# DLRM tower: gather pair products in one fp32 staging buffer shared by Scalar and Vector, split them into hi/lo afterwards, and reorder the tile pipeline

A Trainium2 kernel in raw Bass, reviewed for correctness before it was run.

## The reference

~~~python
import numpy as np
import jax
import jax.numpy as jnp
def _softmax(x, axis=-1):
    return jax.nn.softmax(x, axis=axis)
def _gelu(x):
    return jax.nn.gelu(x, approximate=True)
def _silu(x):
    return jax.nn.silu(x)
def _sigmoid(x):
    return jax.nn.sigmoid(x)
def _layernorm(x, axis=-1, eps=1e-05):
    m = jnp.mean(x, axis=axis, keepdims=True)
    v = jnp.var(x, axis=axis, keepdims=True)
    return (x - m) / jnp.sqrt(v + eps)
def _scatter_add(tgt, idx, src, axis=0):
    return tgt.at[idx].add(src)
def _segment_sum(src, seg, n):
    return jax.ops.segment_sum(src, seg, n)
kernel_name = 'mk_dlrm_tower_d1_rec_r8_9e8956'
def setup_inputs(seed: int=0):
    np.random.seed(seed)
    _w = jnp.asarray
    def _rec_inputs():
        import jax
        import jax.numpy as jnp
        _tk = jax.random.key(seed)
        dense_ctx = jax.random.normal(jax.random.fold_in(_tk, 190), (512, 16), jnp.float32)
        ids = jnp.stack([jax.random.randint(jax.random.fold_in(_tk, 200 + f), (512,), 0, v, jnp.int32) for f, v in enumerate([1000, 1000, 125000, 1250, 1000, 12500, 1250, 1250, 1000, 12500, 1000, 1250, 1250, 1250, 1000, 1000, 1000, 1000, 12500, 12500, 1000, 1250, 1250, 1250, 12500, 12500, 1000])], axis=1)
        tbl_0 = 0.05 * jax.random.normal(jax.random.fold_in(_tk, 500 + 0), (1000, 128), jnp.float32)
        tbl_1 = 0.05 * jax.random.normal(jax.random.fold_in(_tk, 500 + 1), (1000, 128), jnp.float32)
        tbl_2 = 0.05 * jax.random.normal(jax.random.fold_in(_tk, 500 + 2), (125000, 128), jnp.float32)
        tbl_3 = 0.05 * jax.random.normal(jax.random.fold_in(_tk, 500 + 3), (1250, 128), jnp.float32)
        tbl_4 = 0.05 * jax.random.normal(jax.random.fold_in(_tk, 500 + 4), (1000, 128), jnp.float32)
        tbl_5 = 0.05 * jax.random.normal(jax.random.fold_in(_tk, 500 + 5), (12500, 128), jnp.float32)
        tbl_6 = 0.05 * jax.random.normal(jax.random.fold_in(_tk, 500 + 6), (1250, 128), jnp.float32)
        tbl_7 = 0.05 * jax.random.normal(jax.random.fold_in(_tk, 500 + 7), (1250, 128), jnp.float32)
        tbl_8 = 0.05 * jax.random.normal(jax.random.fold_in(_tk, 500 + 8), (1000, 128), jnp.float32)
        tbl_9 = 0.05 * jax.random.normal(jax.random.fold_in(_tk, 500 + 9), (12500, 128), jnp.float32)
        tbl_10 = 0.05 * jax.random.normal(jax.random.fold_in(_tk, 500 + 10), (1000, 128), jnp.float32)
        tbl_11 = 0.05 * jax.random.normal(jax.random.fold_in(_tk, 500 + 11), (1250, 128), jnp.float32)
        tbl_12 = 0.05 * jax.random.normal(jax.random.fold_in(_tk, 500 + 12), (1250, 128), jnp.float32)
        tbl_13 = 0.05 * jax.random.normal(jax.random.fold_in(_tk, 500 + 13), (1250, 128), jnp.float32)
        tbl_14 = 0.05 * jax.random.normal(jax.random.fold_in(_tk, 500 + 14), (1000, 128), jnp.float32)
        tbl_15 = 0.05 * jax.random.normal(jax.random.fold_in(_tk, 500 + 15), (1000, 128), jnp.float32)
        tbl_16 = 0.05 * jax.random.normal(jax.random.fold_in(_tk, 500 + 16), (1000, 128), jnp.float32)
        tbl_17 = 0.05 * jax.random.normal(jax.random.fold_in(_tk, 500 + 17), (1000, 128), jnp.float32)
        tbl_18 = 0.05 * jax.random.normal(jax.random.fold_in(_tk, 500 + 18), (12500, 128), jnp.float32)
        tbl_19 = 0.05 * jax.random.normal(jax.random.fold_in(_tk, 500 + 19), (12500, 128), jnp.float32)
        tbl_20 = 0.05 * jax.random.normal(jax.random.fold_in(_tk, 500 + 20), (1000, 128), jnp.float32)
        tbl_21 = 0.05 * jax.random.normal(jax.random.fold_in(_tk, 500 + 21), (1250, 128), jnp.float32)
        tbl_22 = 0.05 * jax.random.normal(jax.random.fold_in(_tk, 500 + 22), (1250, 128), jnp.float32)
        tbl_23 = 0.05 * jax.random.normal(jax.random.fold_in(_tk, 500 + 23), (1250, 128), jnp.float32)
        tbl_24 = 0.05 * jax.random.normal(jax.random.fold_in(_tk, 500 + 24), (12500, 128), jnp.float32)
        tbl_25 = 0.05 * jax.random.normal(jax.random.fold_in(_tk, 500 + 25), (12500, 128), jnp.float32)
        tbl_26 = 0.05 * jax.random.normal(jax.random.fold_in(_tk, 500 + 26), (1000, 128), jnp.float32)
        _rk = jax.random.fold_in(_tk, 7)
        W_top1 = 0.0161733 * jax.random.normal(jax.random.fold_in(_tk, 801), (3823, 512), jnp.float32)
        W_top2 = 0.0441942 * jax.random.normal(jax.random.fold_in(_tk, 802), (512, 256), jnp.float32)
        W_top3 = 0.0625 * jax.random.normal(jax.random.fold_in(_tk, 803), (256, 1), jnp.float32)
        b_top1 = jnp.zeros((512,), jnp.float32)
        b_top2 = jnp.zeros((256,), jnp.float32)
        return (dense_ctx, ids, tbl_0, tbl_1, tbl_2, tbl_3, tbl_4, tbl_5, tbl_6, tbl_7, tbl_8, tbl_9, tbl_10, tbl_11, tbl_12, tbl_13, tbl_14, tbl_15, tbl_16, tbl_17, tbl_18, tbl_19, tbl_20, tbl_21, tbl_22, tbl_23, tbl_24, tbl_25, tbl_26, W_top1, b_top1, W_top2, b_top2, W_top3)
    dense_ctx, ids, tbl_0, tbl_1, tbl_2, tbl_3, tbl_4, tbl_5, tbl_6, tbl_7, tbl_8, tbl_9, tbl_10, tbl_11, tbl_12, tbl_13, tbl_14, tbl_15, tbl_16, tbl_17, tbl_18, tbl_19, tbl_20, tbl_21, tbl_22, tbl_23, tbl_24, tbl_25, tbl_26, W_top1, b_top1, W_top2, b_top2, W_top3 = _rec_inputs()
    def _L0_rec_setup():
        import jax, jax.numpy as jnp
        import numpy as np
        NUM_FEATURES = 27
        FEATURE_DIM = 128
        BATCH = 2048
        _TRIU_I, _TRIU_J = np.triu_indices(NUM_FEATURES, k=1)
        key = jax.random.key(seed)
        embeddings = jax.random.normal(key, (BATCH, NUM_FEATURES, FEATURE_DIM), dtype=jnp.float32)
        return {'embeddings': embeddings}
    _L0_rec_all = _L0_rec_setup()
    _L0_rec_in = {k: v for k, v in _L0_rec_all.items() if k in ()}
    del _L0_rec_all
    return {'dense_ctx': dense_ctx, 'ids': ids, 'tbl_0': tbl_0, 'tbl_1': tbl_1, 'tbl_2': tbl_2, 'tbl_3': tbl_3, 'tbl_4': tbl_4, 'tbl_5': tbl_5, 'tbl_6': tbl_6, 'tbl_7': tbl_7, 'tbl_8': tbl_8, 'tbl_9': tbl_9, 'tbl_10': tbl_10, 'tbl_11': tbl_11, 'tbl_12': tbl_12, 'tbl_13': tbl_13, 'tbl_14': tbl_14, 'tbl_15': tbl_15, 'tbl_16': tbl_16, 'tbl_17': tbl_17, 'tbl_18': tbl_18, 'tbl_19': tbl_19, 'tbl_20': tbl_20, 'tbl_21': tbl_21, 'tbl_22': tbl_22, 'tbl_23': tbl_23, 'tbl_24': tbl_24, 'tbl_25': tbl_25, 'tbl_26': tbl_26, 'W_top1': W_top1, 'b_top1': b_top1, 'W_top2': W_top2, 'b_top2': b_top2, 'W_top3': W_top3}
def reference(dense_ctx, ids, tbl_0, tbl_1, tbl_2, tbl_3, tbl_4, tbl_5, tbl_6, tbl_7, tbl_8, tbl_9, tbl_10, tbl_11, tbl_12, tbl_13, tbl_14, tbl_15, tbl_16, tbl_17, tbl_18, tbl_19, tbl_20, tbl_21, tbl_22, tbl_23, tbl_24, tbl_25, tbl_26, W_top1, b_top1, W_top2, b_top2, W_top3):
    import jax
    import jax.numpy as jnp
    def _L0_rec_ref(embeddings):
        import jax, jax.numpy as jnp
        import numpy as np
        NUM_FEATURES = 27
        FEATURE_DIM = 128
        BATCH = 2048
        _TRIU_I, _TRIU_J = np.triu_indices(NUM_FEATURES, k=1)
        B = embeddings.shape[0]
        interactions = jnp.einsum('bfd,bgd->bfg', embeddings, embeddings)
        flat_interactions = interactions[:, _TRIU_I, _TRIU_J]
        flat_embeddings = embeddings.reshape(B, -1)
        return jnp.concatenate([flat_embeddings, flat_interactions], axis=1)
    e = jnp.stack([tbl_0[ids[:, 0]], tbl_1[ids[:, 1]], tbl_2[ids[:, 2]], tbl_3[ids[:, 3]], tbl_4[ids[:, 4]], tbl_5[ids[:, 5]], tbl_6[ids[:, 6]], tbl_7[ids[:, 7]], tbl_8[ids[:, 8]], tbl_9[ids[:, 9]], tbl_10[ids[:, 10]], tbl_11[ids[:, 11]], tbl_12[ids[:, 12]], tbl_13[ids[:, 13]], tbl_14[ids[:, 14]], tbl_15[ids[:, 15]], tbl_16[ids[:, 16]], tbl_17[ids[:, 17]], tbl_18[ids[:, 18]], tbl_19[ids[:, 19]], tbl_20[ids[:, 20]], tbl_21[ids[:, 21]], tbl_22[ids[:, 22]], tbl_23[ids[:, 23]], tbl_24[ids[:, 24]], tbl_25[ids[:, 25]], tbl_26[ids[:, 26]]], axis=1)
    z = _L0_rec_ref(e)
    z = z.reshape(z.shape[0], -1)
    h = jnp.concatenate([z, dense_ctx], axis=1)
    h = jnp.maximum(h @ W_top1 + b_top1, 0.0)
    h = jnp.maximum(h @ W_top2 + b_top2, 0.0)
    y = h @ W_top3
    return y
_drawn_inputs = setup_inputs
def setup_inputs(seed=0):
    import zlib
    import numpy as np
    out = dict(_drawn_inputs(seed))
    spreads = {'b_top1': (0.0, 0.1), 'b_top2': (0.0, 0.1)}
    factors = {}
    for name, (base, spread) in spreads.items():
        noise = np.random.default_rng([zlib.crc32(name.encode()), seed]).standard_normal(out[name].shape)
        drawn = base * np.exp(spread * noise) if base else spread * noise
        out[name] = jnp.asarray(drawn.astype(out[name].dtype))
    for name, factor in factors.items():
        out[name] = (out[name] * factor).astype(out[name].dtype)
    return out
~~~

## The kernel before

This version passed the check below.

~~~python
import concourse.bass as bass
from concourse import mybir
from contextlib import ExitStack
def dlrm_tower(nc, dense_ctx, ids, tables, W_top1, b_top1, W_top2, b_top2, W_top3, y_out):
    f32, f32r, i32 = mybir.dt.float32, mybir.dt.float32r, mybir.dt.int32
    ALU = mybir.AluOpType
    ACT = mybir.ActivationFunctionType
    P = 128
    B, F = ids.shape
    D = tables[0].shape[1]
    CTX = dense_ctx.shape[1]
    H1, H2 = W_top2.shape
    NT = B // P
    QF = 4
    NQ = -(-F // QF)
    RING = 14
    SPG = 4
    ROWS = P // SPG
    FM = F + F % 2
    NG = P // SPG
    GP = 8
    PG = NG // GP
    GSTEP = 256
    CI = -(-(F + 1) // 4)
    CTX_AT = 3 * ROWS
    STAGE = 10
    PER_DMA = 2
    PAIR0 = F * D
    CTX0 = PAIR0 + F * (F - 1) // 2
    HC = H1 // P
    MC = H2 // P
    assert B == NT * P and D == P and CTX < ROWS and H1 == 512 and F == 4 * CI - 1 and F <= ROWS
    def pair_row(f):
        return PAIR0 + f * (F - 1) - f * (f - 1) // 2
    def place(f):
        return divmod(f, CI)
    def quad_features(q):
        return range(QF * q, min(QF * q + QF, F))
    ctx = ExitStack()
    with ctx:
        def sb(name, shape, dt):
            return ctx.enter_context(nc.sbuf_tensor(name, shape, dt))
        def sem(name):
            return ctx.enter_context(nc.semaphore(name))
        w_hi = sb("w_hi", [P, F, H1], f32r)
        w_lo = sb("w_lo", [P, F, H1], f32r)
        w_pairs = sb("w_pairs", [P, CI, H1], f32)
        e = sb("e", [P, 2, 2, P, ROWS], f32r)
        wp = e[:, 0, :, :, :].rearrange("p h b f -> p h (b f)")[:, :, 0:CI * H1].rearrange(
            "p h (c n) -> p h c n", n=H1)
        x_hi = sb("x_hi", [P, CI, P], f32r)
        x_lo = sb("x_lo", [P, CI, P], f32r)
        rows = sb("rows", [P, RING, D], f32)
        stage = sb("stage", [P, STAGE, H1], f32)
        h1 = stage[:, 0, :]
        h1T = stage[:, 0, :].rearrange("p (c b) -> p c b", c=HC)
        h2T = stage[:, 0, 0:MC * P].rearrange("p (m b) -> p m b", m=MC)
        y_row = stage[0:1, 0, MC * P:MC * P + P]
        w2 = stage[:, 1:3, :].rearrange("p a (c n) -> p (a c) n", n=H2)
        y = stage[:, 3:10, :].rearrange("p a n -> p (a n)").rearrange("p (g m) -> p g m", m=SPG * FM)
        ids_sb = sb("ids_sb", [P, NT, F], i32)
        ctx_sb = sb("ctx_sb", [P, NT, CTX], f32)
        b2 = sb("b2", [P, MC], f32)
        w3 = sb("w3", [P, MC], f32)
        ident = sb("ident", [P, P], f32)
        h1_ps = [ctx.enter_context(nc.psum_tensor(f"h1_ps{i}", [P, H1], f32)) for i in range(2)]
        tp_ps = [ctx.enter_context(nc.psum_tensor(f"tp_ps{i}", [P, QF, P], f32)) for i in range(2)]
        gram_ps = ctx.enter_context(nc.psum_tensor("gram_ps", [P, 4 * 512], f32))
        h1T_ps = gram_ps[:, 0:1024].rearrange("p (h n) -> p h n", h=2)[:, :, 0:HC // 2 * P]
        h2_ps = gram_ps[:, 1024:2048].rearrange("p (m n) -> p m n", m=MC)[:, :, 0:P]
        y_ps = gram_ps[0:1, 1024 + P:1024 + 2 * P]
        ids0_loaded = sem("ids0_loaded")
        ids_loaded = sem("ids_loaded")
        ctx_loaded = sem("ctx_loaded")
        ident_zeroed = sem("ident_zeroed")
        ident_ready = sem("ident_ready")
        pads_ready = sem("pads_ready")
        rows_landed = [sem(f"rows_landed{i}") for i in range(RING)]
        w_landed = [sem(f"w_landed{i}") for i in range(STAGE // PER_DMA)]
        pairs_zeroed = sem("pairs_zeroed")
        pairs_loaded = sem("pairs_loaded")
        w_hi_ready = sem("w_hi_ready")
        w_lo_ready = sem("w_lo_ready")
        small_loaded = sem("small_loaded")
        transposed = sem("transposed")
        e_hi_ready = sem("e_hi_ready")
        e_lo_ready = sem("e_lo_ready")
        gram_done = sem("gram_done")
        e_used = sem("e_used")
        half_a_ready = sem("half_a_ready")
        y_sum_ready = sem("y_sum_ready")
        x_hi_ready = sem("x_hi_ready")
        x_lo_ready = sem("x_lo_ready")
        wp_hi_ready = sem("wp_hi_ready")
        wp_lo_ready = sem("wp_lo_ready")
        h1_done = sem("h1_done")
        h1_ready = sem("h1_ready")
        h1_transposed = sem("h1_transposed")
        h1T_dve_ready = sem("h1T_dve_ready")
        h1T_act_ready = sem("h1T_act_ready")
        h2_done = sem("h2_done")
        h2_act_ready = sem("h2_act_ready")
        h2_dve_ready = sem("h2_dve_ready")
        y_done = sem("y_done")
        y_ready = sem("y_ready")
        y_stored = sem("y_stored")
        def tile_e(part, t, f0, f1):
            return e[:, min(t, 1), part, :, f0:f1].rearrange("p b f -> p f b")
        def w_sem(c):
            return w_landed[c % STAGE // PER_DMA]
        def w_count(c):
            return 16 * (c // STAGE + 1)
        def gram_view(part, b):
            banks = gram_ps[:, part % 2 * PG * GSTEP:(part % 2 + 1) * PG * GSTEP]
            return banks.rearrange("p (g m) -> p g m", m=GSTEP)[:, :, b * SPG * FM:(b + 1) * SPG * FM]
        def moves(x, half, s):
            gs = slice(half * NG // 2, (half + 1) * NG // 2)
            for q in range(4):
                n = min(CI, F - CI * q)
                to = x[ROWS * q:ROWS * q + F, 0:n, :].rearrange("p c (g s) -> p c g s", s=SPG)
                at = s * FM + CI * q
                yield to[:, :, gs, s], y[ROWS * s:ROWS * s + F, gs, at:at + n].rearrange("p g c -> p c g")
        def pair_weight_loads():
            for f in range(F - 1):
                q, c = place(f)
                yield w_pairs[ROWS * q + f + 1:ROWS * q + F, c, :], W_top1[pair_row(f):pair_row(f) + F - 1 - f, :]
            for q in range(4):
                f = 0
                while f < min(CI * (q + 1), F) - 1:
                    g0, g1 = max(CI * q, f + 1), min(CI * (q + 1), F)
                    c = place(g0)[1]
                    at = pair_row(f) + g0 - f - 1
                    if f + 1 < g0 and f + 2 < CI * q + 1:
                        step = pair_row(f + 1) - pair_row(f) - 1
                        src = W_top1[at:at + 2 * step, :].rearrange("(a c) n -> a c n", a=2)[:, 0:g1 - g0, :]
                        yield w_pairs[ROWS * q + f:ROWS * q + f + 2, c:c + g1 - g0, :], src
                        f += 2
                    else:
                        src = W_top1[at:at + g1 - g0, :].rearrange("(a c) n -> a c n", a=1)
                        yield w_pairs[ROWS * q + f:ROWS * q + f + 1, c:c + g1 - g0, :], src
                        f += 1
            yield w_pairs[CTX_AT:CTX_AT + CTX, CI - 1, :], W_top1[CTX0:CTX0 + CTX, :]
            yield w_pairs[CTX_AT + CTX:CTX_AT + CTX + 1, CI - 1, :], b_top1.rearrange("(a n) -> a n", a=1)
        X_STEPS = [("sum", part) for part in range(5)]
        for s in range(3):
            X_STEPS += [("move", (0, s)), ("sum", 5 + s)]
        X_STEPS += [("move", (0, 3))] + [("move", (1, s)) for s in range(SPG)]
        N_PAIR_LOADS = len(list(pair_weight_loads()))
        block = ctx.enter_context(nc.Block())
        @block.sync
        def _(sp):
            ids_v = ids.rearrange("(t p) f -> p t f", p=P)
            sp.dma_start(ids_sb[:, 0, :], ids_v[:, 0, :]).then_inc(ids0_loaded, 16)
            pair_loads = list(pair_weight_loads())
            n_pair_loads = len(pair_loads)
            for c in range(0, F, PER_DMA):
                n = min(PER_DMA, F - c)
                if c >= STAGE:
                    sp.wait_ge(w_lo_ready, c + n - STAGE)
                elif c >= 4:
                    sp.wait_ge(rows_landed[c - 4], 16)
                sp.dma_start(stage[:, c % STAGE:c % STAGE + n, :],
                             W_top1[c * D:(c + n) * D, :].rearrange("(c p) n -> p c n", p=P)).then_inc(w_sem(c), 16)
                if c == 0:
                    sp.dma_start(ids_sb[:, 1:NT, :], ids_v[:, 1:NT, :]).then_inc(ids_loaded, 16)
                    sp.dma_start(ctx_sb[:, :, :], dense_ctx.rearrange("(t p) f -> p t f", p=P)).then_inc(ctx_loaded, 16)
                if c >= STAGE - PER_DMA:
                    if c == STAGE - PER_DMA:
                        sp.wait_ge(pairs_zeroed, 1)
                    for _ in range(3):
                        dst, src = pair_loads.pop(0)
                        sp.dma_start(dst, src).then_inc(pairs_loaded, 16)
            for dst, src in pair_loads:
                sp.dma_start(dst, src).then_inc(pairs_loaded, 16)
            assert n_pair_loads == N_PAIR_LOADS
            sp.wait_ge(w_lo_ready, F)
            sp.dma_start(w2, W_top2.rearrange("(c p) n -> p c n", p=P)).then_inc(small_loaded, 16)
            with nc.allow_non_contiguous_dma(reason="256 values"):
                sp.dma_start(b2[:, :], b_top2.rearrange("(m p) -> p m", p=P)).then_inc(small_loaded, 16)
                sp.dma_start(w3[:, :], W_top3.rearrange("(m p) o -> p (m o)", p=P)).then_inc(small_loaded, 16)
            for t in range(NT):
                sp.wait_ge(y_ready, t + 1)
                sp.dma_start(y_out[t * P:(t + 1) * P, :].rearrange("p o -> o p"), y_row).then_inc(y_stored, 16)
            sp.wait_ge(y_stored, 16 * NT)
        @block.gpsimd
        def _(pool):
            nc.gpsimd.memset(ident[:, :], 0.0).then_inc(ident_zeroed, 1)
            pool.wait_ge(ident_zeroed, 1)
            nc.gpsimd.affine_select(out=ident[:, :], in_=ident[:, :], compare_op=ALU.not_equal, fill=1.0,
                                    base=0, pattern=[[-1, P]], channel_multiplier=1).then_inc(ident_ready, 1)
            for k in range(NT * NQ):
                t, q = divmod(k, NQ)
                if k == 0:
                    pool.wait_ge(ids0_loaded, 16)
                if k == NQ:
                    pool.wait_ge(ids_loaded, 16)
                for f in quad_features(q):
                    n = t * F + f
                    if n >= RING:
                        old_t, old_f = divmod(n - RING, F)
                        pool.wait_ge(transposed, old_t * NQ + old_f // QF + 1)
                    nc.gpsimd.indirect_dma_start(
                        rows[:, n % RING, :], None, tables[f],
                        bass.IndirectOffsetOnAxis(ids_sb[:, t, f:f + 1], 0)).then_inc(rows_landed[n % RING], 16)
        @block.scalar
        def _(act):
            def split_w(c):
                act.wait_ge(w_sem(c), w_count(c))
                nc.scalar.activation(w_hi[:, c, :], stage[:, c % STAGE, :], ACT.Copy).then_inc(w_hi_ready, 1)
            def split_e(t, q):
                k = t * NQ + q
                fs = quad_features(q)
                if t == 0:
                    for c in fs:
                        split_w(c)
                if t >= 2:
                    act.wait_ge(e_used, k - NQ + 1)
                    if q == 0:
                        act.wait_ge(gram_done, GP * t)
                act.wait_ge(transposed, k + 1)
                last = nc.scalar.activation(tile_e(0, t, fs[0], fs[-1] + 1), tp_ps[k % 2][:, 0:len(fs), :], ACT.Copy)
                if q == NQ - 1:
                    if t == 0:
                        act.wait_ge(pads_ready, 7)
                    else:
                        act.wait_ge(h1_done, t)
                    last = nc.scalar.activation(x_hi[CTX_AT:CTX_AT + CTX, CI - 1, :],
                                                tp_ps[k % 2][0:CTX, QF - 1, :], ACT.Copy)
                last.then_inc(e_hi_ready, 1)
            def half_a(t, part):
                act.wait_ge(gram_done, GP * t + part + 1)
                if part == 0 and t == 0:
                    act.wait_ge(w_lo_ready, F)
                if part == 0 and t >= 1:
                    act.wait_ge(x_lo_ready, 2 * SPG * t)
                nc.scalar.activation(y[:, part * PG:(part + 1) * PG, :], gram_view(part, 0), ACT.Copy,
                                     scale=0.5).then_inc(half_a_ready, 1)
            def move_x(t, half, s):
                act.wait_ge(y_sum_ready, GP * t + GP // 2 * (half + 1))
                if t >= 1:
                    act.wait_ge(h1_done, t)
                for dst, src in moves(x_hi, half, s):
                    last = nc.scalar.activation(dst, src, ACT.Copy)
                last.then_inc(x_hi_ready, 1)
            def make_x(t, steps):
                for kind, which in steps:
                    if kind == "sum":
                        half_a(t, which)
                    else:
                        move_x(t, *which)
            def split_wp():
                act.wait_ge(gram_done, GP)
                act.wait_ge(e_used, NQ)
                act.wait_ge(pairs_loaded, 16 * N_PAIR_LOADS)
                for c in range(CI):
                    nc.scalar.activation(wp[:, 0, c, :], w_pairs[:, c, :], ACT.Copy).then_inc(wp_hi_ready, 1)
            def relu_h1(t):
                act.wait_ge(h1_done, t + 1)
                if t == 0:
                    act.wait_ge(w_lo_ready, F)
                else:
                    act.wait_ge(y_stored, 16 * t)
                for half in range(2):
                    cols = slice(half * H1 // 2, (half + 1) * H1 // 2)
                    nc.scalar.activation(h1[:, cols], h1_ps[t % 2][:, cols], ACT.Relu).then_inc(h1_ready, 1)
            def copy_h1T(t):
                act.wait_ge(h1_transposed, 2 * t + 2)
                nc.scalar.activation(h1T[:, HC // 2:HC, :].rearrange("p c b -> p (c b)"), h1T_ps[:, 1, :],
                                     ACT.Copy).then_inc(h1T_act_ready, 1)
            def relu_h2(t):
                act.wait_ge(h2_done, t + 1)
                if t == 0:
                    act.wait_ge(small_loaded, 48)
                nc.scalar.activation(h2T[:, 0, :], h2_ps[:, 0, :], ACT.Relu, bias=b2[:, 0:1]).then_inc(h2_act_ready, 1)
            for q in range(NQ):
                split_e(0, q)
            split_e(1, 0)
            make_x(0, X_STEPS[0:4])
            split_e(1, 1)
            make_x(0, X_STEPS[4:8])
            split_e(1, 2)
            make_x(0, X_STEPS[8:])
            split_e(1, 3)
            split_wp()
            split_e(1, 4)
            relu_h1(0)
            split_e(1, 5)
            copy_h1T(0)
            relu_h2(0)
            split_e(1, 6)
            make_x(1, X_STEPS)
            for t in range(2, NT):
                split_e(t, 0)
                split_e(t, 1)
                relu_h1(t - 1)
                split_e(t, 2)
                copy_h1T(t - 1)
                split_e(t, 3)
                relu_h2(t - 1)
                split_e(t, 4)
                split_e(t, 5)
                split_e(t, 6)
                make_x(t, X_STEPS)
            relu_h1(NT - 1)
            copy_h1T(NT - 1)
            relu_h2(NT - 1)
        @block.vector
        def _(dve):
            def split_w(c):
                dve.wait_ge(w_hi_ready, c + 1)
                nc.vector.tensor_tensor(w_lo[:, c, :], stage[:, c % STAGE, :], w_hi[:, c, :],
                                        ALU.subtract).then_inc(w_lo_ready, 1)
            def split_e(t, q):
                k = t * NQ + q
                fs = quad_features(q)
                if t == 0 and q >= 1:
                    for c in fs:
                        split_w(c)
                dve.wait_ge(e_hi_ready, k + 1)
                last = nc.vector.tensor_tensor(tile_e(1, t, fs[0], fs[-1] + 1), tp_ps[k % 2][:, 0:len(fs), :],
                                               tile_e(0, t, fs[0], fs[-1] + 1), ALU.subtract)
                if q == NQ - 1:
                    last = nc.vector.tensor_tensor(x_lo[CTX_AT:CTX_AT + CTX, CI - 1, :],
                                                   tp_ps[k % 2][0:CTX, QF - 1, :],
                                                   x_hi[CTX_AT:CTX_AT + CTX, CI - 1, :], ALU.subtract)
                last.then_inc(e_lo_ready, 1)
            def add_b(t, part):
                dve.wait_ge(half_a_ready, GP * t + part + 1)
                sums = y[:, part * PG:(part + 1) * PG, :]
                nc.vector.tensor_tensor(sums, sums, gram_view(part, 1), ALU.add).then_inc(y_sum_ready, 1)
            def move_x(t, half, s):
                dve.wait_ge(x_hi_ready, SPG * (2 * t + half) + s + 1)
                for (dst, src), (hi, _) in zip(moves(x_lo, half, s), moves(x_hi, half, s)):
                    last = nc.vector.tensor_tensor(dst, src, hi, ALU.subtract)
                last.then_inc(x_lo_ready, 1)
            def make_x(t, steps):
                for kind, which in steps:
                    if kind == "sum":
                        add_b(t, which)
                    else:
                        move_x(t, *which)
            def split_wp():
                for c in range(CI):
                    dve.wait_ge(wp_hi_ready, c + 1)
                    nc.vector.tensor_tensor(wp[:, 1, c, :], w_pairs[:, c, :], wp[:, 0, c, :],
                                            ALU.subtract).then_inc(wp_lo_ready, 1)
            def copy_h1T(t):
                dve.wait_ge(h1_transposed, 2 * t + 1)
                nc.vector.tensor_copy(h1T[:, 0:HC // 2, :].rearrange("p c b -> p (c b)"),
                                      h1T_ps[:, 0, :]).then_inc(h1T_dve_ready, 1)
            def relu_h2(t):
                dve.wait_ge(h2_done, t + 1)
                if t == 0:
                    dve.wait_ge(small_loaded, 48)
                nc.vector.tensor_scalar(h2T[:, 1, :], h2_ps[:, 1, :], b2[:, 1:2], 0.0,
                                        ALU.add, ALU.max).then_inc(h2_dve_ready, 1)
            def copy_y(t):
                dve.wait_ge(y_done, t + 1)
                nc.vector.tensor_copy(y_row, y_ps).then_inc(y_ready, 1)
            def zero_unused():
                for i in range(2):
                    for part in range(2):
                        nc.vector.memset(e[:, i, part, :, F:ROWS].bitcast(f32), 0.0).then_inc(pads_ready, 1)
                for x in (x_hi, x_lo):
                    nc.vector.memset(x[:, :, :].bitcast(f32), 0.0).then_inc(pads_ready, 1)
                dve.wait_ge(pads_ready, 6)
                nc.vector.memset(x_hi[CTX_AT:P, CI - 1, :].bitcast(f32), 1.0).then_inc(pads_ready, 1)
            nc.vector.memset(w_pairs[:, :, :], 0.0).then_inc(pairs_zeroed, 1)
            for c in quad_features(0):
                split_w(c)
            zero_unused()
            for q in range(NQ):
                split_e(0, q)
            split_e(1, 0)
            make_x(0, X_STEPS[0:4])
            split_e(1, 1)
            make_x(0, X_STEPS[4:8])
            split_e(1, 2)
            make_x(0, X_STEPS[8:])
            split_e(1, 3)
            split_wp()
            split_e(1, 4)
            split_e(1, 5)
            copy_h1T(0)
            relu_h2(0)
            copy_y(0)
            split_e(1, 6)
            make_x(1, X_STEPS)
            for t in range(2, NT):
                split_e(t, 0)
                split_e(t, 1)
                split_e(t, 2)
                copy_h1T(t - 1)
                split_e(t, 3)
                relu_h2(t - 1)
                split_e(t, 4)
                copy_y(t - 1)
                split_e(t, 5)
                split_e(t, 6)
                make_x(t, X_STEPS)
            copy_h1T(NT - 1)
            relu_h2(NT - 1)
            copy_y(NT - 1)
        @block.tensor
        def _(pe):
            def transposes(t, q):
                k = t * NQ + q
                if k == 0:
                    pe.wait_ge(ident_ready, 1)
                if k >= 2:
                    pe.wait_ge(e_lo_ready, k - 1)
                for i, f in enumerate(quad_features(q)):
                    n = t * F + f
                    pe.wait_ge(rows_landed[n % RING], 16 * (n // RING + 1))
                    last = nc.tensor.transpose(tp_ps[k % 2][:, i, :], rows[:, n % RING, :], ident[:, :])
                if q == NQ - 1:
                    if t == 0:
                        pe.wait_ge(ctx_loaded, 16)
                    last = nc.tensor.transpose(tp_ps[k % 2][0:CTX, QF - 1, :], ctx_sb[:, t, :], ident[:, :])
                last.then_inc(transposed, 1)
            def embeddings_h1(t, q, first=0, end=QF):
                if q == 0 and first == 0 and t >= 2:
                    pe.wait_ge(h1_ready, 2 * (t - 1))
                pe.wait_ge(e_lo_ready, t * NQ + q + 1)
                for f in quad_features(q)[first:end]:
                    if t == 0:
                        pe.wait_ge(w_lo_ready, f + 1)
                    out, hi, lo = h1_ps[t % 2][:, :], tile_e(0, t, f, f + 1)[:, 0, :], tile_e(1, t, f, f + 1)[:, 0, :]
                    nc.tensor.matmul(out, hi, w_hi[:, f, :], start=f == 0, stop=False)
                    nc.tensor.matmul(out, hi, w_lo[:, f, :], start=False, stop=False)
                    last = nc.tensor.matmul(out, lo, w_hi[:, f, :], start=False, stop=False)
                    if f == quad_features(q)[-1]:
                        last.then_inc(e_used, 1)
            def gram(t, part):
                if part == 0:
                    pe.wait_ge(e_lo_ready, (t + 1) * NQ)
                    if t == 0:
                        pe.wait_ge(pads_ready, 7)
                if part == 1 and t >= 1:
                    pe.wait_ge(y_ready, t)
                if part >= 2:
                    pe.wait_ge(y_sum_ready, GP * t + part - 1)
                for g in range(PG):
                    b = SPG * (part * PG + g)
                    at = (part % 2 * PG + g) * GSTEP
                    pair = e[:, min(t, 1), :, b:b + SPG, :]
                    last = nc.tensor.matmul(gram_ps[:, at:at + 2 * SPG * FM],
                                            pair[:, 0, :, :].rearrange("p s f -> p (s f)"),
                                            pair[:, :, :, 0:FM], start=True, stop=True)
                last.then_inc(gram_done, 1)
            def pairs_h1(t):
                pe.wait_ge(x_lo_ready, 2 * SPG * (t + 1))
                for c in range(CI):
                    if t == 0:
                        pe.wait_ge(wp_lo_ready, c + 1)
                    out = h1_ps[t % 2][:, :]
                    nc.tensor.matmul(out, x_hi[:, c, :], wp[:, 0, c, :], start=False, stop=False)
                    nc.tensor.matmul(out, x_hi[:, c, :], wp[:, 1, c, :], start=False, stop=False)
                    last = nc.tensor.matmul(out, x_lo[:, c, :], wp[:, 0, c, :], start=False, stop=c == CI - 1)
                last.then_inc(h1_done, 1)
            def transpose_h1(t):
                for half in range(2):
                    pe.wait_ge(h1_ready, 2 * t + half + 1)
                    for i in range(HC // 2):
                        c = half * HC // 2 + i
                        last = nc.tensor.transpose(h1T_ps[:, half, i * P:(i + 1) * P], h1[:, c * P:(c + 1) * P],
                                                   ident[:, :])
                    last.then_inc(h1_transposed, 1)
            def layer2(t):
                if t == 0:
                    pe.wait_ge(small_loaded, 48)
                for c in range(HC):
                    if c == 0:
                        pe.wait_ge(h1T_dve_ready, t + 1)
                    if c == HC // 2:
                        pe.wait_ge(h1T_act_ready, t + 1)
                    for m in range(MC):
                        last = nc.tensor.matmul(h2_ps[:, m, :], w2[:, c, m * P:(m + 1) * P], h1T[:, c, :],
                                                start=c == 0, stop=c == HC - 1)
                last.then_inc(h2_done, 1)
            def layer3(t):
                pe.wait_ge(h2_act_ready, t + 1)
                pe.wait_ge(h2_dve_ready, t + 1)
                for m in range(MC):
                    last = nc.tensor.matmul(y_ps, w3[:, m:m + 1], h2T[:, m, :], start=m == 0, stop=m == MC - 1)
                last.then_inc(y_done, 1)
            def grams(t, f):
                gram(t, 0)
                for part in range(1, GP):
                    embeddings_h1(t, f // QF, f % QF, f % QF + 1)
                    f += 1
                    gram(t, part)
                if t + 1 < NT:
                    transposes(t + 1, 0)
                for f in range(f, F):
                    embeddings_h1(t, f // QF, f % QF, f % QF + 1)
            transposes(0, 0)
            for q in range(NQ - 1):
                transposes(0, q + 1)
                embeddings_h1(0, q)
            transposes(1, 0)
            gram(0, 0)
            gram(0, 1)
            embeddings_h1(0, 6, 0, 2)
            gram(0, 2)
            embeddings_h1(0, 6, 2)
            gram(0, 3)
            transposes(1, 1)
            gram(0, 4)
            embeddings_h1(1, 0, 0, 2)
            gram(0, 5)
            embeddings_h1(1, 0, 2)
            transposes(1, 2)
            gram(0, 6)
            embeddings_h1(1, 1, 0, 2)
            gram(0, 7)
            embeddings_h1(1, 1, 2)
            transposes(1, 3)
            embeddings_h1(1, 2)
            transposes(1, 4)
            embeddings_h1(1, 3)
            pairs_h1(0)
            transposes(1, 5)
            transpose_h1(0)
            embeddings_h1(1, 4, 0, 1)
            layer2(0)
            embeddings_h1(1, 4, 1, 2)
            layer3(0)
            transposes(1, 6)
            embeddings_h1(1, 4, 2, 3)
            grams(1, 19)
            for t in range(2, NT):
                transposes(t, 1)
                pairs_h1(t - 1)
                embeddings_h1(t, 0)
                transposes(t, 2)
                transpose_h1(t - 1)
                embeddings_h1(t, 1)
                transposes(t, 3)
                layer2(t - 1)
                embeddings_h1(t, 2, 0, 2)
                transposes(t, 4)
                layer3(t - 1)
                embeddings_h1(t, 2, 2)
                transposes(t, 5)
                embeddings_h1(t, 3, 0, 2)
                transposes(t, 6)
                embeddings_h1(t, 3, 2)
                grams(t, 16)
            pairs_h1(NT - 1)
            transpose_h1(NT - 1)
            layer2(NT - 1)
            layer3(NT - 1)
_TABLES = [f"tbl_{f}" for f in range(27)]
_INS = ["dense_ctx", "ids"] + _TABLES + ["W_top1", "b_top1", "W_top2", "b_top2", "W_top3"]
def kernel(**inputs):
    import numpy as _np
    import concourse.bacc as _bacc
    from concourse import mybir as _mybir
    from concourse.bass_utils import run_bass_kernel_spmd as _run
    nc = _bacc.Bacc("TRN2", target_bir_lowering=False, num_devices=1, dynamic_dma_scratch_size=2048)
    arrays, aps = {}, {}
    for name in _INS:
        a = _np.ascontiguousarray(inputs[name])
        arrays[f"in_{name}"] = a
        aps[name] = nc.dram_tensor(f"in_{name}", a.shape, _mybir.dt.from_np(a.dtype), kind="ExternalInput").ap()
    y = nc.dram_tensor("out_y", (aps["ids"].shape[0], 1), _mybir.dt.from_np(_np.dtype("float32")),
                       kind="ExternalOutput").ap()
    dlrm_tower(nc, aps["dense_ctx"], aps["ids"], [aps[n] for n in _TABLES], aps["W_top1"], aps["b_top1"],
               aps["W_top2"], aps["b_top2"], aps["W_top3"], y)
    return _run(nc, [arrays], core_ids=[0]).results[0]["out_y"]
~~~

## The change

Instead of each engine moving every Gram block itself (Scalar into `x_hi`, Vector into `x_lo`), the two engines share the scattered moves by sample slot: Scalar takes s=0,1 and Vector takes s=2,3, into a plain fp32 buffer. Three dense runs then produce `x_hi` and `x_lo`. The buffer costs no new SBUF: tile 0 borrows weight-stage slots 0 and 1 (`x_first`), and later tiles borrow `w_pairs` once it has been split into `wp` (`x_later`). The next tile's first quads are also pulled into the tail of the Gram phase, so PE has work while x is being made.

~~~diff
--- before.py
+++ after.py
@@ -57,8 +57,10 @@
         h2T = stage[:, 0, 0:MC * P].rearrange("p (m b) -> p m b", m=MC)
         y_row = stage[0:1, 0, MC * P:MC * P + P]
         w2 = stage[:, 1:3, :].rearrange("p a (c n) -> p (a c) n", n=H2)
         y = stage[:, 3:10, :].rearrange("p a n -> p (a n)").rearrange("p (g m) -> p g m", m=SPG * FM)
+        x_first = stage[:, 0:2, :].rearrange("p a n -> p (a n)")[:, 0:CI * P].rearrange("p (c b) -> p c b", c=CI)
+        x_later = w_pairs[:, :, 0:P]
         ids_sb = sb("ids_sb", [P, NT, F], i32)
         ctx_sb = sb("ctx_sb", [P, NT, CTX], f32)
         b2 = sb("b2", [P, MC], f32)
         w3 = sb("w3", [P, MC], f32)
@@ -88,8 +90,11 @@
         gram_done = sem("gram_done")
         e_used = sem("e_used")
         half_a_ready = sem("half_a_ready")
         y_sum_ready = sem("y_sum_ready")
+        x_zeroed = sem("x_zeroed")
+        x_act_moved = sem("x_act_moved")
+        x_dve_moved = sem("x_dve_moved")
         x_hi_ready = sem("x_hi_ready")
         x_lo_ready = sem("x_lo_ready")
         wp_hi_ready = sem("wp_hi_ready")
         wp_lo_ready = sem("wp_lo_ready")
@@ -112,9 +117,10 @@
             return 16 * (c // STAGE + 1)
         def gram_view(part, b):
             banks = gram_ps[:, part % 2 * PG * GSTEP:(part % 2 + 1) * PG * GSTEP]
             return banks.rearrange("p (g m) -> p g m", m=GSTEP)[:, :, b * SPG * FM:(b + 1) * SPG * FM]
-        def moves(x, half, s):
+        def moves(t, half, s):
+            x = x_first if t == 0 else x_later
             gs = slice(half * NG // 2, (half + 1) * NG // 2)
             for q in range(4):
                 n = min(CI, F - CI * q)
                 to = x[ROWS * q:ROWS * q + F, 0:n, :].rearrange("p c (g s) -> p c g s", s=SPG)
@@ -140,12 +146,14 @@
                         yield w_pairs[ROWS * q + f:ROWS * q + f + 1, c:c + g1 - g0, :], src
                         f += 1
             yield w_pairs[CTX_AT:CTX_AT + CTX, CI - 1, :], W_top1[CTX0:CTX0 + CTX, :]
             yield w_pairs[CTX_AT + CTX:CTX_AT + CTX + 1, CI - 1, :], b_top1.rearrange("(a n) -> a n", a=1)
-        X_STEPS = [("sum", part) for part in range(5)]
-        for s in range(3):
-            X_STEPS += [("move", (0, s)), ("sum", 5 + s)]
-        X_STEPS += [("move", (0, 3))] + [("move", (1, s)) for s in range(SPG)]
+        X_RUNS = [(P, 0, 3), (P, 3, CI - 1), (CTX_AT, CI - 1, CI)]
+        NR = len(X_RUNS)
+        def run_of(t, x, run):
+            partitions, c0, c1 = run
+            x = x if x is not None else x_first if t == 0 else x_later
+            return x[0:partitions, c0:c1, :]
         N_PAIR_LOADS = len(list(pair_weight_loads()))
         block = ctx.enter_context(nc.Block())
         @block.sync
         def _(sp):
@@ -172,9 +180,9 @@
                         sp.dma_start(dst, src).then_inc(pairs_loaded, 16)
             for dst, src in pair_loads:
                 sp.dma_start(dst, src).then_inc(pairs_loaded, 16)
             assert n_pair_loads == N_PAIR_LOADS
-            sp.wait_ge(w_lo_ready, F)
+            sp.wait_ge(x_lo_ready, NR)
             sp.dma_start(w2, W_top2.rearrange("(c p) n -> p c n", p=P)).then_inc(small_loaded, 16)
             with nc.allow_non_contiguous_dma(reason="256 values"):
                 sp.dma_start(b2[:, :], b_top2.rearrange("(m p) -> p m", p=P)).then_inc(small_loaded, 16)
                 sp.dma_start(w3[:, :], W_top3.rearrange("(m p) o -> p (m o)", p=P)).then_inc(small_loaded, 16)
@@ -231,24 +239,30 @@
                 act.wait_ge(gram_done, GP * t + part + 1)
                 if part == 0 and t == 0:
                     act.wait_ge(w_lo_ready, F)
                 if part == 0 and t >= 1:
-                    act.wait_ge(x_lo_ready, 2 * SPG * t)
+                    act.wait_ge(x_dve_moved, t)
                 nc.scalar.activation(y[:, part * PG:(part + 1) * PG, :], gram_view(part, 0), ACT.Copy,
                                      scale=0.5).then_inc(half_a_ready, 1)
             def move_x(t, half, s):
                 act.wait_ge(y_sum_ready, GP * t + GP // 2 * (half + 1))
+                if t == 0:
+                    act.wait_ge(x_zeroed, 1)
+                if t == 1:
+                    act.wait_ge(wp_lo_ready, CI)
+                if t >= 2:
+                    act.wait_ge(x_lo_ready, NR * t)
+                for dst, src in moves(t, half, s):
+                    last = nc.scalar.activation(dst, src, ACT.Copy)
+                if half == 1 and s == 1:
+                    last.then_inc(x_act_moved, 1)
+            def split_x(t):
+                act.wait_ge(x_act_moved, t + 1)
+                act.wait_ge(x_dve_moved, t + 1)
                 if t >= 1:
                     act.wait_ge(h1_done, t)
-                for dst, src in moves(x_hi, half, s):
-                    last = nc.scalar.activation(dst, src, ACT.Copy)
-                last.then_inc(x_hi_ready, 1)
-            def make_x(t, steps):
-                for kind, which in steps:
-                    if kind == "sum":
-                        half_a(t, which)
-                    else:
-                        move_x(t, *which)
+                for run in X_RUNS:
+                    nc.scalar.activation(run_of(t, x_hi, run), run_of(t, None, run), ACT.Copy).then_inc(x_hi_ready, 1)
             def split_wp():
                 act.wait_ge(gram_done, GP)
                 act.wait_ge(e_used, NQ)
                 act.wait_ge(pairs_loaded, 16 * N_PAIR_LOADS)
@@ -271,37 +285,54 @@
                 act.wait_ge(h2_done, t + 1)
                 if t == 0:
                     act.wait_ge(small_loaded, 48)
                 nc.scalar.activation(h2T[:, 0, :], h2_ps[:, 0, :], ACT.Relu, bias=b2[:, 0:1]).then_inc(h2_act_ready, 1)
+            def sums(t, first, end):
+                for part in range(first, end):
+                    half_a(t, part)
             for q in range(NQ):
                 split_e(0, q)
             split_e(1, 0)
-            make_x(0, X_STEPS[0:4])
+            sums(0, 0, 4)
             split_e(1, 1)
-            make_x(0, X_STEPS[4:8])
+            sums(0, 4, 5)
+            move_x(0, 0, 0)
+            sums(0, 5, 6)
             split_e(1, 2)
-            make_x(0, X_STEPS[8:])
+            move_x(0, 0, 1)
+            sums(0, 6, 8)
+            move_x(0, 1, 0)
+            move_x(0, 1, 1)
+            split_x(0)
             split_e(1, 3)
             split_wp()
             split_e(1, 4)
             relu_h1(0)
             split_e(1, 5)
             copy_h1T(0)
             relu_h2(0)
             split_e(1, 6)
-            make_x(1, X_STEPS)
-            for t in range(2, NT):
-                split_e(t, 0)
-                split_e(t, 1)
-                relu_h1(t - 1)
-                split_e(t, 2)
-                copy_h1T(t - 1)
-                split_e(t, 3)
-                relu_h2(t - 1)
-                split_e(t, 4)
-                split_e(t, 5)
-                split_e(t, 6)
-                make_x(t, X_STEPS)
+            for t in range(1, NT):
+                sums(t, 0, 5)
+                move_x(t, 0, 0)
+                sums(t, 5, 6)
+                move_x(t, 0, 1)
+                sums(t, 6, 8)
+                if t + 1 < NT:
+                    split_e(t + 1, 0)
+                move_x(t, 1, 0)
+                move_x(t, 1, 1)
+                split_x(t)
+                if t + 1 < NT:
+                    split_e(t + 1, 1)
+                    split_e(t + 1, 2)
+                    relu_h1(t)
+                    split_e(t + 1, 3)
+                    copy_h1T(t)
+                    split_e(t + 1, 4)
+                    relu_h2(t)
+                    split_e(t + 1, 5)
+                    split_e(t + 1, 6)
             relu_h1(NT - 1)
             copy_h1T(NT - 1)
             relu_h2(NT - 1)
         @block.vector
@@ -328,18 +359,24 @@
                 dve.wait_ge(half_a_ready, GP * t + part + 1)
                 sums = y[:, part * PG:(part + 1) * PG, :]
                 nc.vector.tensor_tensor(sums, sums, gram_view(part, 1), ALU.add).then_inc(y_sum_ready, 1)
             def move_x(t, half, s):
-                dve.wait_ge(x_hi_ready, SPG * (2 * t + half) + s + 1)
-                for (dst, src), (hi, _) in zip(moves(x_lo, half, s), moves(x_hi, half, s)):
-                    last = nc.vector.tensor_tensor(dst, src, hi, ALU.subtract)
-                last.then_inc(x_lo_ready, 1)
-            def make_x(t, steps):
-                for kind, which in steps:
-                    if kind == "sum":
-                        add_b(t, which)
-                    else:
-                        move_x(t, *which)
+                dve.wait_ge(y_sum_ready, GP * t + GP // 2 * (half + 1))
+                if t == 0:
+                    dve.wait_ge(x_zeroed, 1)
+                if t == 1:
+                    dve.wait_ge(wp_lo_ready, CI)
+                if t >= 2:
+                    dve.wait_ge(x_lo_ready, NR * t)
+                for dst, src in moves(t, half, s):
+                    last = nc.vector.tensor_copy(dst, src)
+                if half == 1 and s == 3:
+                    last.then_inc(x_dve_moved, 1)
+            def split_x(t):
+                for i, run in enumerate(X_RUNS):
+                    dve.wait_ge(x_hi_ready, NR * t + i + 1)
+                    nc.vector.tensor_tensor(run_of(t, x_lo, run), run_of(t, None, run), run_of(t, x_hi, run),
+                                            ALU.subtract).then_inc(x_lo_ready, 1)
             def split_wp():
                 for c in range(CI):
                     dve.wait_ge(wp_hi_ready, c + 1)
                     nc.vector.tensor_tensor(wp[:, 1, c, :], w_pairs[:, c, :], wp[:, 0, c, :],
@@ -356,8 +393,11 @@
                                         ALU.add, ALU.max).then_inc(h2_dve_ready, 1)
             def copy_y(t):
                 dve.wait_ge(y_done, t + 1)
                 nc.vector.tensor_copy(y_row, y_ps).then_inc(y_ready, 1)
+            def sums(t, first, end):
+                for part in range(first, end):
+                    add_b(t, part)
             def zero_unused():
                 for i in range(2):
                     for part in range(2):
                         nc.vector.memset(e[:, i, part, :, F:ROWS].bitcast(f32), 0.0).then_inc(pads_ready, 1)
@@ -370,35 +410,51 @@
                 split_w(c)
             zero_unused()
             for q in range(NQ):
                 split_e(0, q)
+            dve.wait_ge(w_lo_ready, F)
+            nc.vector.memset(x_first, 0.0).then_inc(x_zeroed, 1)
             split_e(1, 0)
-            make_x(0, X_STEPS[0:4])
+            sums(0, 0, 4)
             split_e(1, 1)
-            make_x(0, X_STEPS[4:8])
+            sums(0, 4, 5)
+            move_x(0, 0, 2)
+            sums(0, 5, 6)
             split_e(1, 2)
-            make_x(0, X_STEPS[8:])
+            move_x(0, 0, 3)
+            sums(0, 6, 8)
+            move_x(0, 1, 2)
+            move_x(0, 1, 3)
+            split_x(0)
             split_e(1, 3)
             split_wp()
             split_e(1, 4)
             split_e(1, 5)
             copy_h1T(0)
             relu_h2(0)
             copy_y(0)
             split_e(1, 6)
-            make_x(1, X_STEPS)
-            for t in range(2, NT):
-                split_e(t, 0)
-                split_e(t, 1)
-                split_e(t, 2)
-                copy_h1T(t - 1)
-                split_e(t, 3)
-                relu_h2(t - 1)
-                split_e(t, 4)
-                copy_y(t - 1)
-                split_e(t, 5)
-                split_e(t, 6)
-                make_x(t, X_STEPS)
+            for t in range(1, NT):
+                sums(t, 0, 5)
+                move_x(t, 0, 2)
+                sums(t, 5, 6)
+                move_x(t, 0, 3)
+                sums(t, 6, 8)
+                if t + 1 < NT:
+                    split_e(t + 1, 0)
+                move_x(t, 1, 2)
+                move_x(t, 1, 3)
+                split_x(t)
+                if t + 1 < NT:
+                    split_e(t + 1, 1)
+                    split_e(t + 1, 2)
+                    split_e(t + 1, 3)
+                    copy_h1T(t)
+                    split_e(t + 1, 4)
+                    relu_h2(t)
+                    copy_y(t)
+                    split_e(t + 1, 5)
+                    split_e(t + 1, 6)
             copy_h1T(NT - 1)
             relu_h2(NT - 1)
             copy_y(NT - 1)
         @block.tensor
@@ -448,10 +504,12 @@
                                             pair[:, 0, :, :].rearrange("p s f -> p (s f)"),
                                             pair[:, :, :, 0:FM], start=True, stop=True)
                 last.then_inc(gram_done, 1)
             def pairs_h1(t):
-                pe.wait_ge(x_lo_ready, 2 * SPG * (t + 1))
                 for c in range(CI):
+                    for i, (_, first, _) in enumerate(X_RUNS):
+                        if c == first:
+                            pe.wait_ge(x_lo_ready, NR * t + i + 1)
                     if t == 0:
                         pe.wait_ge(wp_lo_ready, c + 1)
                     out = h1_ps[t % 2][:, :]
                     nc.tensor.matmul(out, x_hi[:, c, :], wp[:, 0, c, :], start=False, stop=False)
@@ -488,13 +546,17 @@
                 gram(t, 0)
                 for part in range(1, GP):
                     embeddings_h1(t, f // QF, f % QF, f % QF + 1)
                     f += 1
+                    if part == 6 and t + 1 < NT:
+                        transposes(t + 1, 0)
                     gram(t, part)
-                if t + 1 < NT:
-                    transposes(t + 1, 0)
                 for f in range(f, F):
                     embeddings_h1(t, f // QF, f % QF, f % QF + 1)
+                if t + 1 < NT:
+                    embeddings_h1(t + 1, 0)
+                    transposes(t + 1, 1)
+                    transposes(t + 1, 2)
             transposes(0, 0)
             for q in range(NQ - 1):
                 transposes(0, q + 1)
                 embeddings_h1(0, q)
@@ -529,25 +591,25 @@
             transposes(1, 6)
             embeddings_h1(1, 4, 2, 3)
             grams(1, 19)
             for t in range(2, NT):
-                transposes(t, 1)
                 pairs_h1(t - 1)
-                embeddings_h1(t, 0)
-                transposes(t, 2)
+                embeddings_h1(t, 1, 0, 2)
+                transposes(t, 3)
                 transpose_h1(t - 1)
-                embeddings_h1(t, 1)
-                transposes(t, 3)
+                embeddings_h1(t, 1, 2)
+                transposes(t, 4)
                 layer2(t - 1)
                 embeddings_h1(t, 2, 0, 2)
-                transposes(t, 4)
                 layer3(t - 1)
+                transposes(t, 5)
                 embeddings_h1(t, 2, 2)
-                transposes(t, 5)
-                embeddings_h1(t, 3, 0, 2)
+                embeddings_h1(t, 3, 0, 1)
                 transposes(t, 6)
-                embeddings_h1(t, 3, 2)
-                grams(t, 16)
+                embeddings_h1(t, 3, 1, 2)
+                if t + 1 < NT:
+                    embeddings_h1(t, 3, 2)
+                grams(t, 16 if t + 1 < NT else 14)
             pairs_h1(NT - 1)
             transpose_h1(NT - 1)
             layer2(NT - 1)
             layer3(NT - 1)
~~~

## The check

The check is the build for the chip, then a run in the instruction-level simulator with its race detector on. The run must end, and the outputs must be finite and agree with the reference within bounds. The ways it can end:

A. it passes
B. a data race: two accesses to the same memory (SBUF, PSUM or DRAM) that nothing orders, a PSUM bank conflict among them
C. a semaphore race: a wait that different increments can meet, or an increment or clear that is not ordered with a wait and can change what the wait sees
D. deadlock or hang: instructions wait on each other for ever, whether the build finds the cycle, the simulator stops, or the run times out
E. NaN or inf turns up in an output or on the way
F. wrong values: finite, but they differ from the reference by more than the check allows
G. a read of memory that was never written or still holds another tile's data, or an access out of bounds
H. the build refuses the kernel: no space, an operand or instruction that the hardware rules do not allow, or a check of the builder such as low-precision accumulation
I. the chip stops the program with an error

## The review, before the run

Sizes: NT=4, NQ=7, CI=7, GP=8, NR=3.

**`x_first` (stage slot 0 and 384 columns of slot 1).** Earlier users are weight chunks 20 and 21. Vector runs `dve.wait_ge(w_lo_ready, F)` before the memset, and each `w_lo` follows its `w_hi`, so Scalar's reads are covered too. Both engines wait `x_zeroed` before moving. Later users are `w2` in slots 1–2, now behind `sp.wait_ge(x_lo_ready, NR)`, and `relu_h1(0)` in slot 0, behind `h1_done`, which PE reaches only after all three `x_lo` runs. Safe.

**`x_later` (`w_pairs[:, :, 0:P]`).** It is never cleared, so this is the place deserving least trust.
- Moves fill rows 32q..32q+26, columns c<7 for q<3 and c<6 for q=3.
- Rows 27..31 of each quadrant still hold the initial zero memset, because every pair load stays inside 32q..32q+26.
- The exception is the context and bias rows at partitions 96..112, c=6. The run `(CTX_AT, CI - 1, CI)` stops at partition 96, so those weights never reach `x_hi`, and its context and ones rows survive.
- Tile 1 waits `wp_lo_ready` CI, after both engines' reads of `w_pairs`. Tiles 2 and 3 wait `x_lo_ready` 3t, after both splits of the previous tile. Safe.

**Two engines writing x at once.** Elements `g*4+s` with s in {0,1} and {2,3} are disjoint. The earlier version already let Scalar write x_hi slot s+1 while Vector read slot s unordered, so interleaving at 4 bytes is accepted.

**Same-engine dependencies.** Notes on VectorE say its pipeline drain does not protect a read after a write.
- Vector waits `y_sum_ready` before reading its own sums.
- Scalar waits `x_act_moved` before reading its own moves.
- Vector's split waits `x_hi_ready`, which Scalar raises only after `x_dve_moved`.
- Each moved counter rises on that engine's last move: (1,1) and (1,3).

**y reuse.** `half_a(t,0)` waits `x_dve_moved` t. Scalar's own moves were covered in `split_x(t-1)`. Half 0 needs parts 0–3 (8t+4), half 1 needs 8t+8. Safe.

**x_hi / x_lo reuse.** Scalar waits `h1_done` t before rewriting. PE waits 3t+1, 3t+2 and 3t+3 at c=0, 3 and 6, matching the run starts.

**e buffer.** `split_e(t+1,0)` waits every Gram of tile t and `e_used` 7t+1. PE still finishes all quads of tile t before quad 0 of t+1, so the `e_used` count stays in order.

**PSUM.**
- `transposes(t+1,0)` before part 6 needs `e_lo_ready` 7(t+1)-1, already met by `gram(t,0)`.
- Early `embeddings_h1(t+1,0)` waits `h1_ready` 2t, so its bank was evacuated. It is the other h1 bank from the one `pairs_h1(t)` still accumulates in.
- `gram(t,0)` reuses the h1T banks after `split_e(t,6)`, which follows `copy_h1T(t-1)` on both engines.
- `gram(t,1)` waits `y_ready`. The PSUM page's bank-by-quadrant rule is kept.

**Deadlock walk.**
- After the Grams, PE blocks on `split_e(t+1,0)`. Both engines place it after `sums(t,6,8)`, which needs only finished Grams.
- `pairs_h1(t)` needs `split_x(t)`, which comes before `split_e(t+1,1)`; `transposes(t+1,1)` and `(t+1,2)` are already issued.
- `copy_y(t)` precedes `split_e(t+1,5)` on Vector, and PE runs `layer3` before `transposes(t+1,5)`. `layer3` needs both `relu_h2`, which need transposes only up to quad 4. No cycle.
- Gathers for `transposes(t+1,0)` need ring slots freed by quads 3–4 of tile t. Fine.

**Feature coverage.** Tile 1 enters `grams` at 19 after 18. Tile 2 covers 0–15 then 16. Tile 3 covers 0–13 then 14. Each feature appears once.

**Semaphores.** Each new one has a single incrementing engine, so no wait is ambiguous.

**Shapes and numerics.** Views are 3-D, start partitions are multiples of 32, and matched operands agree. The extra fp32 copy is exact. Vector's moves now have one SBUF input, removing the cross-quadrant pair of inputs.

Chances: A 90, B 4, C 1, D 2, E 0.5, F 1, G 0.5, H 1, I 0.
Forecast: A.

## The result

The version passed the check.

## An earlier try

An earlier version of this change failed with a data race:

~~~text
RaceCondition: Single-core race (core 0)
WRITE(stage) without proper synchronization with prior op READ(stage) which is DVE instruction #34, but this WRITE is only synchronized with DVE instructions through #33.
Prior Instruction I-1023 : DVE TensorTensor wait:S[w_hi_ready]>=21 out=[dt.float32r@w_lo_set+10240:[[13824, 128], [1, 512]]] in=[dt.float32@stage_set:[[5120, 128], [1, 512]], dt.float32r@w_hi_set+10240:[[13824, 128], [1, 512]]] op=AluOpType.subtract  update:S[w_lo_ready]++1
Current Instruction I-1041 : DVE Memset out=[dt.float32@stage_set:[[5120, 128], [1, 896]]] mode=Const constant=0  update:S[x_zeroed]++1
~~~

From that version to this one:

~~~diff
--- before.py
+++ after.py
@@ -361,8 +361,12 @@
                 nc.vector.tensor_tensor(sums, sums, gram_view(part, 1), ALU.add).then_inc(y_sum_ready, 1)
             def move_x(t, half, s):
                 dve.wait_ge(y_sum_ready, GP * t + GP // 2 * (half + 1))
-                if t >= 1:
-                    dve.wait_ge(x_hi_ready, NR * t)
+                if t == 0:
+                    dve.wait_ge(x_zeroed, 1)
+                if t == 1:
+                    dve.wait_ge(wp_lo_ready, CI)
+                if t >= 2:
+                    dve.wait_ge(x_lo_ready, NR * t)
                 for dst, src in moves(t, half, s):
                     last = nc.vector.tensor_copy(dst, src)
                 if half == 1 and s == 3:
@@ -407,6 +411,7 @@
             zero_unused()
             for q in range(NQ):
                 split_e(0, q)
+            dve.wait_ge(w_lo_ready, F)
             nc.vector.memset(x_first, 0.0).then_inc(x_zeroed, 1)
             split_e(1, 0)
             sums(0, 0, 4)
~~~

## Why

The earlier try decides the riskiest place. It raced at `nc.vector.memset(x_first, 0.0)`, which writes `stage` slot 0 and 384 columns of slot 1 (896 = 7 × 128). The prior access is the Vector subtract waiting `S[w_hi_ready]>=21`, so `split_w(20)`, and chunk 20 sits in slot 0. Both instructions are on Vector, yet code order alone was not accepted as ordering for this write after read.

The count explains "#33":
- 1 memset of `w_pairs`, 4 `split_w` and 7 memsets in `zero_unused` make 12.
- `split_e(0, 0)` adds 1.
- Quads 1 to 4 add 5 each, which reaches 33, the subtract of `split_e(0, 4)`.
- `split_w(20)` is 34.

The chain that reached 33 runs through the transposes. `transposes(0, 6)` has k = 6 and waits `e_lo_ready` 5, the mark of `split_e(0, 4)`. Scalar's copy follows that transpose, and Vector's `e_hi_ready` wait follows the copy. Nothing in that chain covers `split_w(20)`, nor `split_w(21)`, which reads slot 1.

The added `dve.wait_ge(w_lo_ready, F)` asks for 27 subtracts, so it covers both. Each `w_lo` waited for its `w_hi`, so Scalar's reads of the slots are covered as well.

The same fix changed Vector's waits in `move_x`. The run does not show that those were needed, since the tool names one race only. By the code they look doubled. `dve.wait_ge(y_sum_ready, GP * t + GP // 2 * (half + 1))` needs an `add_b` of the same tile. That `add_b` stands after the memset (t = 0), after `split_wp` (t = 1) and after the previous `split_x` (t ≥ 2). If the detector counts a Vector mark as covering all earlier Vector instructions, as "through #33" suggests, that wait suffices. Not run.

The other places rest on the code and the pass:

- **Slot 1 and `w2`.** `sp.wait_ge(x_lo_ready, NR)` holds the load back until all three runs of tile 0 are split. With the old wait on `w_lo_ready` the load could land on `x_first` while it is in use. Not run.
- **`x_later`.** Only tiles 1 to 3 write it, after both engines have read `w_pairs` for `wp`. The moves rewrite rows 32q to 32q+26. Rows 27 to 31 of each quadrant keep the first memset, as no pair load touches them. Column block 6 from partition 96 still holds context and bias weights, and `(CTX_AT, CI - 1, CI)` stops short of it. A run of `P` partitions there would copy weights over the context rows of `x_hi`. Not run.
- **Split after moves.** Scalar waits `x_act_moved` and `x_dve_moved` at t+1, and each rises once per tile, on its engine's last move. Vector's split follows through `x_hi_ready`.
- **`x_hi` and `x_lo` reuse.** Scalar waits `h1_done` t before rewriting, and Vector's split comes after it. PE waits 3t+1, 3t+2 and 3t+3 at c = 0, 3 and 6.
- **`y` reuse.** `half_a(t, 0)` waits `x_dve_moved` t; Scalar's own reads were closed in `split_x(t-1)`.
- **New PE order.** In `grams(t)`, PE stops at `embeddings_h1(t + 1, 0)` for `split_e(t + 1, 0)`. Scalar and Vector place that after `sums(t, 6, 8)`, which needs only Grams that PE issued earlier. Its bank was emptied, by `pe.wait_ge(h1_ready, 2 * (t - 1))` for that tile.

The evidence does not settle which of the remaining new waits could be left out.

## On a chip

The Trainium skill's page "VectorE: DVE Perf Modes" says two SBUF inputs of one Vector instruction starting in different quadrants can hang the chip together with a later Vector instruction; the old Vector moves had such pairs and passed the simulator, and the new `tensor_copy` moves have a single input. Scalar and Vector now write interleaved 4-byte elements of one buffer with no order between them, and nothing shown tells of a chip run of that. The rounding of the copies to float32r on silicon is likewise not shown.

## The review in hindsight

The forecast was right. The deciding step is the `x_first` paragraph: it found the earlier users of the two slots, chunks 20 and 21, and quoted `dve.wait_ge(w_lo_ready, F)` as what orders the memset after them. That is the very line whose absence made the earlier try race.

Two real flaws are small. Least trust went to `x_later` because it is never cleared, while the one place shown to break was the borrowed weight slots. And its rule for one engine was stated as read after write only; the race found was a write after a read on Vector, so the rule should cover a write after a read too.

The review also credited the new waits in `move_x` without asking whether the `y_sum_ready` wait above them already orders the same accesses.

## What to carry to other kernels

When a change lends a buffer to a new use, list its last readers and writers, the engine that now overwrites it among them, and find a semaphore wait past each one, or an explicit drain for that engine's own accesses. Here the detector did not accept code order on one engine as ordering a write after that engine's own earlier read. Count how far existing waits already reach: here a chain through transposes covered everything up to one instruction short of the reader. Move the waits of the next borrower too, as the `w2` load did here.
